# A change to a kernel

A Trainium2 kernel in Tile. Each change is traced through the code before it is run; then its result is given, and at the end why.

## The inputs

From the reference program:

~~~python
kernel_name = 'mk_gnn_preln_d1_gnn_r8_57709c'
_drawn_inputs = setup_inputs
def setup_inputs(seed: int=0):
    np.random.seed(seed)
    _w = jnp.asarray
    def _rec_inputs():
        import jax
        import jax.numpy as jnp
        _gk = jax.random.key(seed)
        x = -0.0003713 + 1 * jax.random.normal(jax.random.fold_in(_gk, 1), (12500, 128), jnp.float32)
        src = jax.random.randint(jax.random.fold_in(_gk, 2), (200000,), 0, 12500, jnp.int32)
        dst = jax.random.randint(jax.random.fold_in(_gk, 3), (200000,), 0, 12500, jnp.int32)
        _o = jnp.argsort(dst, stable=True)
        src = src[_o]
        dst = dst[_o]
        return (x, src, dst)
    x, src, dst = _rec_inputs()
    def _L0_gnn_setup():
        import jax, jax.numpy as jnp
        import numpy as np
        N, E, D, H = (12500, 75000, 128, 512)
        key = jax.random.key(seed)
        ks = jax.random.split(key, 9)
        s = 0.05
        return {'z': jax.random.normal(ks[0], (N, D), dtype=jnp.float32), 'edge_index': jax.random.randint(ks[1], (2, E), 0, N, dtype=jnp.int64), 'Wg': jax.random.normal(ks[2], (D, D), dtype=jnp.float32) * s, 'Ws': jax.random.normal(ks[3], (D, D), dtype=jnp.float32) * s, 'bg': jnp.zeros((D,), dtype=jnp.float32), 'W1': jax.random.normal(ks[4], (D, H), dtype=jnp.float32) * s, 'b1': jnp.zeros((H,), dtype=jnp.float32), 'W2': jax.random.normal(ks[5], (H, H), dtype=jnp.float32) * s, 'b2': jnp.zeros((H,), dtype=jnp.float32), 'W3': jax.random.normal(ks[6], (H, D), dtype=jnp.float32) * s, 'b3': jnp.zeros((D,), dtype=jnp.float32)}
    _L0_gnn_all = _L0_gnn_setup()
    _L0_gnn_in = {k: v for k, v in _L0_gnn_all.items() if k in ('Wg', 'Ws', 'bg', 'W1', 'b1', 'W2', 'b2', 'W3', 'b3')}
    del _L0_gnn_all
    return {'x': x, 'src': src, 'dst': dst, 'L0_gnn_Wg': _L0_gnn_in['Wg'], 'L0_gnn_Ws': _L0_gnn_in['Ws'], 'L0_gnn_bg': _L0_gnn_in['bg'], 'L0_gnn_W1': _L0_gnn_in['W1'], 'L0_gnn_b1': _L0_gnn_in['b1'], 'L0_gnn_W2': _L0_gnn_in['W2'], 'L0_gnn_b2': _L0_gnn_in['b2'], 'L0_gnn_W3': _L0_gnn_in['W3'], 'L0_gnn_b3': _L0_gnn_in['b3']}
def setup_inputs(seed=0):
    import zlib
    import numpy as np
    out = dict(_drawn_inputs(seed))
    spreads = {'L0_gnn_bg': (0.0, 0.1),
     'L0_gnn_b1': (0.0, 0.1),
     'L0_gnn_b2': (0.0, 0.1),
     'L0_gnn_b3': (0.0, 0.1)}
    factors = {}
    for name, (base, spread) in spreads.items():
        noise = np.random.default_rng([zlib.crc32(name.encode()), seed]).standard_normal(out[name].shape)
        drawn = base * np.exp(spread * noise) if base else spread * noise
        out[name] = jnp.asarray(drawn.astype(out[name].dtype))
    for name, factor in factors.items():
        out[name] = (out[name] * factor).astype(out[name].dtype)
    return out
~~~

## The kernel

This version passes the check below. Parts that the changes do not touch are left out, as marked.

~~~python
from contextlib import ExitStack
import concourse.bass as bass
import concourse.tile as tile
from concourse import mybir
from concourse._compat import with_exitstack
F32 = mybir.dt.float32
BF16 = mybir.dt.bfloat16
I32 = mybir.dt.int32
U8 = mybir.dt.uint8
AF = mybir.ActivationFunctionType
ALU = mybir.AluOpType
AX = mybir.AxisListType
PSUM = bass.MemoryType.PSUM
P = 128
EPS = 1e-5
CPR = 16
BLK = 512
PIECE = 10
GRP = 8
NRAW = 10
RAW0 = 256
STEP = 112
AHEAD = 26
LATE, SOON = 28, 14
LEAD = 24
QUICK = 1312
SPREAD = 8
BEHIND = 2
EVERY = 4
AT = 3
SHARES = 75, 90
FROM, ENDS = 30, (1480, 1540)
MARGIN = 28
SUMS_AT, BANK = 1 << 25, 2048
AHEAD_OF_USE = 2
EDGE_BANK = 7
TOGETHER = 4
LOADS = 16
TAB_AT = 17728
WINDOWS = ((0, 144), (1496, 88), (1536, 56), (1552, 40))
W_RAW = 160
W = 24
W_MAX = max(W_RAW, *(w for _, w in WINDOWS))
TILE_EVERY = 14
PAST = 255
MAY_BE_OFF = 240
SEEN = 656
TOLD = 14
EARLY, WINDOW_BUFS = 5, 6
NCOPY = 4
GPIECE = 16
GAHEAD = 3
def windowed(ctx, tc, x, src, dst, Wg, Ws, bg, W1, b1, W2, b2, W3, b3, out, flag):
    nc = tc.nc
    N, D = x.shape
    (E,) = src.shape
    H = W1.shape[1]
    HM = H // P
    NT = -(-N // P)
    NP = NT * P
    ROW = CPR * P
    NROW = -(-E // ROW)
    FULL = E // ROW
    REST = E - FULL * ROW
    NCH = -(-E // P)
    LAST = E - (NCH - 1) * P
    NCOL = NROW * CPR
# ... lines 68 to 71 left out
    def raw(c):
        return RAW0 <= c < RAW1 and (c - RAW0) % STEP < GRP
    def first(w, span=per):
        return (span - w) // 2
    def window(c):
        if raw(c):
            return per * (c - c % GRP) + first(W_RAW, per * GRP), W_RAW
        w = [w for c0, w in WINDOWS if c0 <= c][-1]
        return per * c + first(w), w
# ... lines 81 to 94 left out
    for c in slots:
        shares = [n / k * (c < end) for n, k, end in zip(SHARES, within, ENDS)]
        owed = [o + n for o, n in zip(owed, [*shares, 1 - sum(shares)])]
        kind = max(range(3), key=lambda k: owed[k])
# ... lines 99 to 101 left out
    apart = sum(lanes, [])
    blocks, n = [], 0
    for w in [BLK] * (N // BLK - 1) + [BLK // 2] + [P] * 2 + [P - 16]:
        blocks.append((n, w))
        n += w
    blocks.append((n, N - n))
    assert 0 < N - n <= P
    reach = [[] for _ in blocks]
    for c in range(NCH):
        lo, w = window(c)
        for b, (n, m) in enumerate(blocks):
            if lo < n + m and lo + w > n:
                reach[b].append(c)
    across = [[c for c in reach[b] if c in reach[b + 1]] for b in range(len(blocks) - 1)] + [[]]
    inside = [[c for c in cs if c not in across[b] and (b == 0 or c not in across[b - 1])] for b, cs in enumerate(reach)]
    assert all(sum(c in cs for cs in across + inside) == 1 for c in range(NCH))
    def edge_span(b):
        spans = [window(c) for c in across[b]]
        return min(lo for lo, _ in spans), max(lo + w for lo, w in spans)
    CYCLE = BLK // per
    evenly = [b for b in range(len(blocks) - 1) if (b + 1) * BLK == blocks[b + 1][0]]
    edge_from = min((c - CYCLE * b for b in evenly for c in across[b]), default=0)
    edge_long = max((c - CYCLE * b for b in evenly for c in across[b]), default=0) - edge_from + 1
    SPOTS = range(CPR, max(across[evenly[-1]]) // CPR * CPR + CPR)
    def origin(b, at_edge):
        if at_edge:
            return blocks[b + 1][0] - BLK // 2 if b in evenly else edge_span(b)[0]
        return blocks[b][0]
    for b, (n, m) in enumerate(blocks):
        for at_edge, cs in enumerate((inside[b], across[b])):
            for c in cs:
                if c in SPOTS and not raw(c):
                    assert at_edge == ((c - edge_from) % CYCLE < edge_long) and (not at_edge or b in evenly)
                    assert at_edge or n == b * BLK
    dram = ctx.enter_context(tc.tile_pool(name="dram", bufs=1, space=bass.MemoryType.DRAM))
    const = ctx.enter_context(tc.tile_pool(name="const", bufs=1))
    raws = ctx.enter_context(tc.tile_pool(name="raws", bufs=1))
    rows_in = ctx.enter_context(tc.tile_pool(name="rows_in", bufs=AHEAD))
    ps_c = ctx.enter_context(tc.tile_pool(name="ps_c", bufs=1, space=PSUM))
    ps_a = ctx.enter_context(tc.tile_pool(name="ps_a", bufs=2, space=PSUM))
    ps_m = ctx.enter_context(tc.tile_pool(name="ps_m", bufs=4, space=PSUM))
    ps_b = ctx.enter_context(tc.tile_pool(name="ps_b", bufs=1, space=PSUM))
    rsrc = const.tile([P, NRAW, GRP], I32, name="rsrc")
    rdst = const.tile([P, NRAW, GRP], I32, name="rdst")
# ... lines 146 to 149 left out
    setup = tc.tile_pool(name="setup", bufs=1)
    sp = setup.__enter__()
    jp = sp.tile([P, P], I32, name="jp")
    nc.gpsimd.iota(jp, pattern=[[1, P]], base=0, channel_multiplier=-1)
    lane_i = sp.tile([P, W_MAX], I32, name="lane_i")
    nc.gpsimd.iota(lane_i, pattern=[[1, W_MAX]], base=0, channel_multiplier=0)
    chunk_i = sp.tile([NROW, CPR], I32, name="chunk_i")
    nc.gpsimd.iota(chunk_i, pattern=[[1, CPR]], base=0, channel_multiplier=CPR)
    cycle_i = sp.tile([NROW, CPR], I32, name="cycle_i")
    nc.gpsimd.iota(cycle_i, pattern=[[1, CPR]], base=CYCLE - edge_from, channel_multiplier=CPR)
    raw_i = sp.tile([P, NRAW], I32, name="raw_i")
    nc.gpsimd.iota(raw_i, pattern=[[per * STEP, NRAW]], base=window(RAW0)[0], channel_multiplier=0)
    raw_rows = []
    for g in range(NRAW):
        t = raws.tile([P, GRP, D], F32, name=f"raw{g}")
# ... lines 165 to 170 left out
    ident = const.tile([P, P], F32, name="ident")
    nc.vector.tensor_scalar(ident, jp, 0.0, None, op0=ALU.is_equal)
    eps = const.tile([P, 1], F32, name="eps")
    nc.vector.memset(eps, EPS)
    shared = ps_c.tile([P, BLK], F32, name="shared")
# ... lines 176 to 178 left out
    nc.vector.tensor_copy(lane, lane_i)
    def flat(t):
        return t.rearrange("p a b -> p (a b)")
    htab = dram.tile([NP, D], F32, name="htab")
    bytes_at = dram.tile([ahead_of + NROW * ROW + past_end], U8, name="bytes_at")
    tab = const.tile([P, NP], F32, name="tab")
    scol = const.tile([P, NCOL], I32, name="scol")
    places = const.tile([NROW, CPR // EVERY, P], I32, name="places")
    dloc = const.tile([P, NCOL], F32, name="dloc")
    partner = const.tile([P, NROW, CPR // EVERY], F32, name="partner")
    OHS = 5
    oh_bufs = [const.tile([P, GRP, W], F32, name=f"oh{i}") for i in range(OHS)]
    near = const.tile([P, NRAW, GRP], F32, name="near")
    degs = const.tile([P, NT], F32, name="degs")
    found = const.tile([P, NT], F32, name="found")
    firsts = const.tile([NROW, CPR], F32, name="firsts")
    bases = const.tile([NROW, CPR], I32, name="bases")
    spots = const.tile([NROW, CPR], I32, name="spots")
    zeros = const.tile([P, P], BF16, name="zeros")
    nc.vector.memset(zeros, 0.0)
    begins = const.tile([1, NT], I32, name="begins")
    parity = const.tile([P, 2], F32, name="parity")
    for i in range(2):
        nc.vector.tensor_scalar(parity[:, i : i + 1], jp[:, :1], -1.0, float(i * P), op0=ALU.mult, op1=ALU.add)
    def spread(f, k):
        return f[:, :, None].to_broadcast([P, k, D])
    def centre(pool, xt, k, stats, bufs=2):
        nc.vector.tensor_reduce(stats[:, 0], xt, AX.X, ALU.add)
        nc.vector.scalar_tensor_tensor(xt, spread(stats[:, 0], k), -1.0 / D, xt, op0=ALU.mult, op1=ALU.add)
        sq = (pool.tile([P, PIECE, D], F32, name="sq") if bufs > 1 else pool.tile([P, GRP, W_RAW], F32, name="ohr", bufs=1)[:, :, :D])[:, :k]
        if bufs > 1:
            nc.scalar.activation(sq, xt, AF.Square)
        else:
            nc.vector.tensor_tensor(sq, xt, xt, op=ALU.mult)
        nc.vector.tensor_reduce(stats[:, 1], sq, AX.X, ALU.add)
    def factors(stats):
        nc.scalar.activation(stats[:, 1], stats[:, 1], AF.Sqrt, bias=eps, scale=1.0 / D)
        nc.vector.reciprocal(stats[:, 1], stats[:, 1])
    def scale(h, xt, k, stats):
        nc.vector.scalar_tensor_tensor(h, xt, 0.0, spread(stats[:, 1], k), op0=ALU.max, op1=ALU.mult)
    with tc.tile_pool(name="ln", bufs=2) as ln:
        def indices(name, a, pad, keep):
            r = sp.tile([NROW, ROW], I32, name="idx_raw")
# ... lines 222 to 233 left out
            else:
                r8 = sp.tile([NROW, ROW], U8, name="r8")
# ... lines 236 to 238 left out
                past = sp.tile([1, max(ahead_of, past_end)], U8, name="past")
# ... lines 240 to 242 left out
            rf = sp.tile([NROW, ROW], F32, name="idx_f")
            nc.vector.tensor_copy(rf, r)
            if name == "dst":
                by_chunk = rf.rearrange("r (q p) -> r q p", p=P)
                nc.vector.tensor_copy(firsts, by_chunk[:, :, 0])
                base = sp.tile([NROW, CPR], F32, name="base")
                nc.vector.tensor_tensor(base, firsts, lo, op=ALU.max)
                nc.vector.tensor_tensor(base, base, hi, op=ALU.min)
                nc.vector.tensor_copy(bases, base)
                in_bank = []
                for shift, span, add in (
                    (BLK, 2 * BLK, SUMS_AT + BANK), (BLK // 2, BLK, SUMS_AT + EDGE_BANK * BANK)
                ):
                    i = sp.tile([NROW, CPR], I32, name=f"in_bank{len(in_bank)}")
                    nc.vector.tensor_scalar(i, base, float(shift), None, op0=ALU.add)
                    nc.vector.tensor_scalar(i, i, span - 1, None, op0=ALU.bitwise_and)
                    f = sp.tile([NROW, CPR], F32, name=f"in_bank_f{len(in_bank)}")
# ... lines 260 to 263 left out
                at_edge = sp.tile([NROW, CPR], F32, name="at_edge")
# ... lines 265 to 268 left out
                nc.vector.tensor_tensor(
                    by_chunk, by_chunk, base[:, :, None].to_broadcast([NROW, CPR, P]), op=ALU.subtract
                )
            for q0 in range(0, CPR, 4):
                p = ps_m.tile([P, 4, P], F32, name="pm")
                for q in range(4):
                    nc.tensor.transpose(p[:, q, :NROW], rf[:, (q0 + q) * P : (q0 + q + 1) * P], ident[:NROW, :NROW])
                keep(q0, p[:, :, :NROW].rearrange("p q r -> p r q"))
            if name == "dst":
                firsts_of = sp.tile([NROW, CPR // EVERY, P], F32, name="firsts_of")
                nc.vector.memset(firsts_of[:, :, : P // 2], -1.0)
                nc.vector.tensor_copy(firsts_of[:, :, P // 2 :], by_chunk[:, AT::EVERY, : P // 2])
                p = ps_m.tile([P, 4, P], F32, name="pm")
                for q in range(CPR // EVERY):
                    nc.tensor.transpose(p[:, q, :NROW], firsts_of[:, q, :], ident[:NROW, :NROW])
                nc.vector.tensor_copy(partner, p[:, : CPR // EVERY, :NROW].rearrange("p q r -> p r q"))
        def by_row(t):
            return t.rearrange("p (r q) -> p r q", q=CPR)
        def keep_src(q0, p):
            nc.vector.tensor_copy(by_row(scol)[:, :, q0 : q0 + 4], p)
        def keep_dst(q0, p):
            nc.vector.tensor_copy(by_row(dloc)[:, :, q0 : q0 + 4], p)
        pieces = [(0, 4), (4, PIECE - 4)] + [(t, min(PIECE, NT - t)) for t in range(PIECE, NT, PIECE)]
        for i, (t0, k) in enumerate(pieces):
            xt = ln.tile([P, PIECE, D], F32, name="xt", bufs=3)
            whole = min(N - t0 * P, k * P) // P
            rest = min(N - t0 * P, k * P) - whole * P
            if rest:
                nc.vector.memset(xt[:, whole, :], 0.0)
            nc.sync.dma_start(xt[:, :whole, :], x[t0 * P : (t0 + whole) * P, :].rearrange("(t p) d -> p t d", p=P))
            if rest:
                nc.sync.dma_start(xt[:rest, whole, :], x[(t0 + whole) * P : N, :])
            if i == 1:
                indices("src", src, 0, keep_src)
            stats = ps_a.tile([P, BLK], F32, name="agg")[:, : 2 * k].rearrange("p (s t) -> p s t", s=2)
# ... lines 304 to 306 left out
            h = ln.tile([P, PIECE, D], F32, name="h", bufs=2)
            scale(h[:, :k], xt, k, stats)
            nc.sync.dma_start(htab[t0 * P : (t0 + k) * P, :].rearrange("(t p) d -> p t d", p=P), h[:, :k])
            for a in range(0, k, 4):
                n = min(4, k - a)
                p = ps_m.tile([P, 4, P], F32, name="pm")
                for t in range(n):
                    nc.tensor.transpose(p[:, t, :], h[:, a + t, :], ident)
                nc.scalar.copy(tab[:, (t0 + a) * P : (t0 + a + n) * P], p[:, :n, :].rearrange("p t n -> p (t n)"))
        number = sp.tile([NROW, CPR], F32, name="number")
        nc.vector.tensor_copy(number, chunk_i)
        lo, hi, more = (sp.tile([NROW, CPR], F32, name=n) for n in ("lo", "hi", "more"))
# ... lines 319 to 325 left out
        nc.vector.tensor_scalar(lo, lo, 0.0, None, op0=ALU.max)
        nc.vector.tensor_scalar(hi, hi, float(N - W), None, op0=ALU.min)
        indices("dst", dst, pad_dst, keep_dst)
        steps = dloc[:, RAW0:RAW1].rearrange("p (u k) -> p u k", k=STEP)
        nc.vector.tensor_copy(near, steps[:, :, :GRP])
        nc.vector.tensor_tensor(
            steps[:, :, :GRP], rdst, raw_i[:, :, None].to_broadcast([P, NRAW, GRP]), op=ALU.subtract
        )
    setup.__exit__(None, None, None)
    wg = const.tile([P, D], F32, name="wg")
    nc.scalar.dma_start(wg, Wg)
    ws = const.tile([P, D], F32, name="ws")
    nc.scalar.dma_start(ws, Ws)
    w1 = const.tile([P, H], F32, name="w1")
    nc.scalar.dma_start(w1, W1)
    w2 = const.tile([P, HM, H], F32, name="w2")
    nc.scalar.dma_start(w2, W2.rearrange("(k p) f -> p k f", p=P))
    w3 = const.tile([P, HM, D], F32, name="w3")
    nc.scalar.dma_start(w3, W3.rearrange("(k p) f -> p k f", p=P))
    bgc = const.tile([P, 1], F32, name="bgc")
    nc.scalar.dma_start(bgc, bg.rearrange("(p o) -> p o", o=1))
    b1c = const.tile([P, HM], F32, name="b1c")
    b2c = const.tile([P, HM], F32, name="b2c")
    for m in range(HM):
        nc.scalar.dma_start(b1c[:, m : m + 1], b1[m * P : (m + 1) * P].rearrange("(p o) -> p o", o=1))
        nc.scalar.dma_start(b2c[:, m : m + 1], b2[m * P : (m + 1) * P].rearrange("(p o) -> p o", o=1))
    b3c = const.tile([P, 1], F32, name="b3c")
    nc.scalar.dma_start(b3c, b3.rearrange("(p o) -> p o", o=1))
    first_only = const.tile([P, 2], F32, name="first_only")
    nc.vector.memset(first_only[:, :1], -1.0)
    nc.vector.memset(first_only[:, 1:], 0.0)
    both_first = const.tile([P, 2], F32, name="both_first")
    nc.vector.memset(both_first[:, :1], 1.0)
    nc.vector.memset(both_first[:, 1:], 0.0)
    ident_ones = const.tile([P, 1], F32, name="ident_ones")
    nc.vector.memset(ident_ones, 1.0)
    ed = ctx.enter_context(tc.tile_pool(name="ed", bufs=3))
    ml = ctx.enter_context(tc.tile_pool(name="ml", bufs=2))
    rows_t, ohs, acc = {}, {}, {}
    class pe:
        def matmul(*a, **k):
            tc.keep_in_program_order(nc.tensor.matmul(*a, **k))
        def transpose(*a, **k):
            tc.keep_in_program_order(nc.tensor.transpose(*a, **k))
    def sp_dma(*a):
        tc.keep_in_program_order(nc.sync.dma_start(*a))
    def gather(c):
        r = rows_in.tile([P, D], F32, name="rows")
        nc.gpsimd.indirect_dma_start(
            out=r, out_offset=None, in_=htab,
            in_offset=bass.IndirectOffsetOnAxis(ap=scol[:, c : c + 1], axis=0),
        )
        rows_t[c] = r
    def offsets(lane, c, p0):
        r, q = divmod(c, CPR)
        kind = (mybir.EngineType.Activation, mybir.EngineType.DVE)[lane]
        loads, vs = nc.values_load_multi_w_load_instructions(
            places[r : r + 1, q // EVERY, p0 : p0 + LOADS], engines=[kind], min_val=TAB_AT,
            max_val=TAB_AT + (N - 1) * 4,
            skip_runtime_bounds_check_because="src holds rows of x, as the indirect DMAs take it to",
        )
        for ld in loads:
            if lane and last:
                tc.add_manual_dep(
# ... lines 390 to 396 left out
    def two(lane, c, p0):
        by_pair = columns[c].rearrange("p (t i) -> p i t", t=2)
        at_v = dict(offsets(lane, c, p0))
        for p in range(p0, p0 + LOADS, 2):
            a, b = (tab[:, bass.ds((at_v[q] - TAB_AT) // 4, 1)] for q in (p, p + 1))
            yield p, by_pair[:, p // 2], a, b
    def column_copies():
        for c in lanes[0]:
            columns[c] = ed.tile([P, P], F32, name="cols1", bufs=4)
            for p0 in range(0, P, LOADS):
                for p, to, a, b in two(0, c, p0):
                    act.activation(to, both_first, AF.Identity, bias=b, scale=a)
                    if (p + 2) % TOGETHER == 0:
                        yield
    def column_pairs():
        for c in lanes[1]:
            columns[c] = ed.tile([P, P], F32, name="cols2", bufs=6)
            for p0 in range(0, P, LOADS):
                for p, to, a, b in two(1, c, p0):
                    last[:] = [tc.keep_in_program_order(nc.vector.scalar_tensor_tensor(
                        to, first_only, a, b.to_broadcast([P, 2]), op0=ALU.mult, op1=ALU.subtract
                    ))]
                yield
    def turn(c):
        pt, both = ps_m.tile([P, 4, P], F32, name="pm"), columns.pop(c)
        pe.transpose(pt[:, 0, :], both, ident)
        r = ed.tile([P, D], F32, name="turned", bufs=6)
        act.activation(r, pt[:, 0, :], AF.Copy, scale=-1.0 if c in lanes[0] else 1.0)
        rows_t[c] = r
    class act:
        def activation(*a, **k):
            tc.keep_in_program_order(nc.scalar.activation(*a, **k))
        def copy(*a):
            tc.keep_in_program_order(nc.scalar.copy(*a))
    def raw_stats(i):
        return stats_raw[:, :, i * GRP : (i + 1) * GRP]
    def raw_scaled(i):
        h = raw_rows[i]
        scale(h, h, GRP, raw_stats(i))
        for j in range(GRP):
            rows_t[RAW0 + i * STEP + j] = h[:, j]
    nearby, newest = {}, []
    def onehot(g):
        k = min(GRP, NCH - g * GRP)
        is_raw = raw(g * GRP)
        w = W_RAW if is_raw else W
        oh = ed.tile([P, GRP, W_RAW], F32, name="ohr", bufs=1) if is_raw else oh_bufs[g % OHS]
        newest[:] = [nc.vector.tensor_tensor(
            oh[:, :k, :w], lane[:, None, :w].to_broadcast([P, k, w]),
            dloc[:, g * GRP : g * GRP + k][:, :, None].to_broadcast([P, k, w]), op=ALU.is_equal,
        )]
        for c in range(g * GRP, g * GRP + k):
            if c in lanes[0] or c in lanes[1]:
                r, q = divmod(c, CPR)
                nc.vector.scalar_tensor_tensor(
                    oh[:, c % GRP, :W], lane[:, :W], partner[:, r, q // EVERY : q // EVERY + 1], oh[:, c % GRP, :W],
# ... lines 453 to 455 left out
    def told_begins():
        less = flat(ed.tile([P, GRP, W_RAW], F32, name="ohr", bufs=1)).bitcast(U8)
        less = less[:NROW, : NT * CPR].rearrange("r (t q) -> r t q", q=CPR)
        nc.vector.scalar_tensor_tensor(
            less, firsts[:, None, :].to_broadcast([NROW, NT, CPR]), 1.0 / P,
            lane[:NROW, :NT, None].to_broadcast([NROW, NT, CPR]), op0=ALU.mult, op1=ALU.is_lt,
        )
        many = degs[:NROW, :]
        nc.vector.tensor_reduce(many, less, AX.X, ALU.add)
        p = flat(ps_m.tile([P, 4, P], F32, name="pm"))
        pe.matmul(p[:1, :NT], ident_ones[:NROW], many, start=True, stop=True)
        nc.vector.tensor_scalar(begins, p[:1, :NT], float(P), float(ahead_of - P - MAY_BE_OFF), op0=ALU.mult, op1=ALU.add)
    told = {}
    def seen(t):
# ... lines 470 to 478 left out
        w = ed.tile([P, SEEN], U8, name="nearby", bufs=WINDOW_BUFS)
        at_v = bytes_at[bass.ds(told.pop(t), (P - 1) * each + SEEN)]
        sp_dma(w, bass.AP(tensor=at_v.tensor, offset=at_v.offset, ap=[[each, P], [1, SEEN]]))
        nearby[t] = w
    def tallied(t):
# ... lines 484 to 487 left out
        if newest:
            tc.add_manual_dep(
# ... lines 490 to 496 left out
    def checked():
# ... lines 498 to 501 left out
        ext = const.tile([P, 2, k], F32, name="ext")
        nc.vector.memset(ext, 0.0)
        for i, (part, w) in enumerate(parts):
# ... lines 505 to 510 left out
        worst = const.tile([P, 2], F32, name="worst")
# ... lines 512 to 514 left out
    def outside(worst):
        k = N - (NT - 1) * P
        nc.vector.tensor_reduce(worst[:, 1:], found[:, : NT - 1], AX.X, ALU.add)
        nc.vector.tensor_tensor(worst[:k, 1:], worst[:k, 1:], found[:k, NT - 1 :], op=ALU.add)
        p = flat(ps_m.tile([P, 4, P], F32, name="pm"))
        pe.matmul(p[:1, :2], ident_ones, worst, start=True, stop=True)
        missed = const.tile([1, 1], F32, name="missed")
        nc.vector.tensor_scalar(missed, p[:1, 1:2], float(E), None, op0=ALU.not_equal)
        nc.vector.tensor_tensor(flag, p[:1, :1], missed, op=ALU.max)
    rds = {}
    def count(b):
        n, m = blocks[b]
        t0, t1 = n // P, -(-(n + m) // P)
        dg = flat(ps_m.tile([P, 4, P], F32, name="pm"))
        for t in range(t0, t1):
            pe.transpose(dg[:, (t - t0) * P : (t - t0 + 1) * P], degs[:, t : t + 1].to_broadcast([P, P]), ident)
        rd = ml.tile([P, BLK], F32, name="rd", bufs=2)
        act.copy(rd[:, :m], dg[:, n - t0 * P : n - t0 * P + m])
        rds[b] = rd
    edge = {}
    places_of = {}
    def fetch(c):
        r, q = divmod(c, CPR)
        k = next((i for i in range(q, CPR) if raw(r * CPR + i) or r * CPR + i == NCH), CPR)
        least, most = (SUMS_AT, SUMS_AT + 8 * BANK - 4) if c in SPOTS else (0, N - W)
        loads, vs = nc.values_load_multi_w_load_instructions(
            (spots if c in SPOTS else bases)[r : r + 1, q:k], engines=[mybir.EngineType.PE], min_val=least, max_val=most,
            skip_runtime_bounds_check_because="brought between its ends on VectorE",
        )
        for ld in loads:
            tc.keep_in_program_order(ld)
        places_of.update(enumerate(vs, c))
    def fetch_ahead(c):
        for d in range(1, AHEAD_OF_USE + 1):
            if c + d < NCH and not raw(c + d) and c + d not in places_of:
                fetch(c + d)
                return
    def place(c, b, at_edge, a0, a1):
        o = origin(b, at_edge)
        lo, w = window(c)
        if raw(c):
            return slice(max(lo, a0) - o, min(lo + w, a1) - o), slice(max(lo, a0) - lo, min(lo + w, a1) - lo)
        if c not in places_of:
            fetch(c)
        most = min(lo + w, a1) - W
        least = min(max(lo, a0), most)
        at_v = places_of.pop(c)
        if c in SPOTS:
            first_at = SUMS_AT + BANK * (EDGE_BANK if at_edge else 2 - b % 2)
            at_v = at_v.with_bounds(
                min_val=first_at + 4 * (least - o), max_val=first_at + 4 * (most - o), guaranteed_mod_val=0, out_of_modulus=4
            )
            return bass.ds((at_v - first_at) // 4, W), slice(0, W)
        return bass.ds(at_v.with_bounds(min_val=least, max_val=most) - o, W), slice(0, W)
    def cleared(pool, name, w, at=0):
        t = pool.tile([P, BLK], F32, name=name)
        pe.matmul(
            t[:, at : at + w], zeros, zeros[:, :1].to_broadcast([P, w]), start=True, stop=False, skip_group_check=True
        )
        return t
    def add(c):
        rows, oh = rows_t.pop(c), ohs[c // GRP][:, c % GRP]
        b = min(b for b, cs in enumerate(reach) if c in cs)
        n, m = blocks[b]
        if c in across[b]:
            e0, e1 = edge_span(b)
            if c == across[b][0]:
                edge[b] = cleared(ps_b, "edge", e1 - e0, e0 - origin(b, True))
            to, of = place(c, b, True, e0, e1)
            pe.matmul(
                edge[b][:, to], rows, oh[:, of], start=False, stop=(c == across[b][-1]), skip_group_check=True
            )
            if c == across[b][-1]:
                sums = ed.tile([P, 288], F32, name="sums", bufs=4)
                e = e0 - origin(b, True)
                act.copy(sums[:, : e1 - e0], edge.pop(b)[:, e : e + e1 - e0])
                edges[b] = sums
            return
        if b not in acc:
            acc[b] = cleared(ps_a, "agg", m)
        to, of = place(c, b, False, n, n + m)
        pe.matmul(
            acc[b][:, to], rows, oh[:, of], start=False, stop=(c == inside[b][-1]), skip_group_check=True
        )
    edges = {}
    def merged(b, mT):
        n, m = blocks[b]
        rd = rds.pop(b)
        parts = []
        if inside[b]:
            spans = [window(c) for c in inside[b]]
            parts.append((max(min(lo for lo, _ in spans), n), min(max(lo + w for lo, w in spans), n + m), acc[b], n))
        for e in (b - 1, b):
            if e >= 0 and across[e]:
                e0, e1 = edge_span(e)
                parts.append((max(e0, n), min(e1, n + m), edges[e], e0))
        cuts = sorted({a for a0, a1, _, _ in parts for a in (a0, a1)})
        for a0, a1 in zip(cuts, cuts[1:]):
# ... lines 613 to 618 left out
            nc.vector.tensor_tensor(out, s, rd[:, a0 - n : a1 - n], op=ALU.mult)
    xss, stores = {}, []
    def own_part(b):
        n0, n = blocks[b]
        whole = n // P
        if n == BLK:
            xb = ml.tile([P, BLK // P, D], F32, name="xb")
        else:
            xb = ml.tile([P, -(-n // P), D], F32, name=f"xs{b}", bufs=1)
        if whole:
            sp_dma(xb[:, :whole, :], x[n0 : n0 + whole * P, :].rearrange("(t p) d -> p t d", p=P))
        if n > whole * P:
            sp_dma(xb[: n - whole * P, whole, :], x[n0 + whole * P : n0 + n, :])
        xss[b] = xb
    mTs, h0s, h1s, h2s, h3s = {}, {}, {}, {}, {}
    def costs(b):
        n = blocks[b][1]
        return n, 4 * (n / 2400 + 0.003), 0.5 + n / 1200 + (BEHIND if at < lanes[0][-1] else 0)
    def wide(b):
        return (P, 2) if blocks[b][1] <= P else (BLK, 1)
    def mean(b):
        n, mm, hop = costs(b)
        yield 0, 0
        size, bufs = wide(b)
        mTs[b] = ml.tile([P, size], F32, name=f"mT_{size}", bufs=bufs)
        merged(b, mTs[b])
    def part0(b):
        n, mm, hop = costs(b)
        n0 = blocks[b][0]
        yield mm, 0
        p0 = flat(ps_m.tile([P, 4, P], F32, name="pm"))
        pe.matmul(p0[:, :n], ws, tab[:, n0 : n0 + n], start=True, stop=False)
        yield mm, n / 90
        pe.matmul(p0[:, :n], wg, mTs.pop(b)[:, :n], start=False, stop=True)
        size, bufs = wide(b)
        h0s[b] = ml.tile([P, size], F32, name=f"h0_{size}", bufs=bufs)
        act.activation(h0s[b][:, :n], p0[:, :n], AF.Relu, bias=bgc)
    def part1(b, spread):
        n, mm, hop = costs(b)
        size, bufs = wide(b)
        h0, h1s[b] = h0s.pop(b), ml.tile([P, HM, size], F32, name=f"h1_{size}", bufs=bufs)
        for m in range(HM):
            if spread and m > 1:
                yield 0, 0
            yield mm, hop if m == 0 else 0
            p1 = flat(ps_m.tile([P, 4, P], F32, name="pm"))
            pe.matmul(p1[:, :n], w1[:, m * P : (m + 1) * P], h0[:, :n], start=True, stop=True)
            act.activation(h1s[b][:, m, :n], p1[:, :n], AF.Tanh, bias=b1c[:, m : m + 1])
    def part2(b):
        n, mm, hop = costs(b)
        size, bufs = wide(b)
        if n == BLK:
            own_part(b)
        h1, h2s[b] = h1s.pop(b), ml.tile([P, HM, size], F32, name=f"h2_{size}", bufs=bufs)
        for m in range(HM):
            p2 = flat(ps_m.tile([P, 4, P], F32, name="pm"))
            for kk in range(HM):
                yield mm, hop if m == 0 and kk == HM - 1 else 0
                pe.matmul(
                    p2[:, :n], w2[:, kk, m * P : (m + 1) * P], h1[:, kk, :n], start=(kk == 0), stop=(kk == HM - 1)
                )
            act.activation(h2s[b][:, m, :n], p2[:, :n], AF.Tanh, bias=b2c[:, m : m + 1])
    def part3(b):
        n, mm, hop = costs(b)
        h2 = h2s.pop(b)
        p3 = flat(ps_m.tile([P, 4, P], F32, name="pm"))
        for kk in range(HM):
            yield mm, hop if kk == HM - 1 else 0
            pe.matmul(p3[:, :n], w3[:, kk, :], h2[:, kk, :n], start=(kk == 0), stop=(kk == HM - 1))
        size, bufs = wide(b)
        h3s[b] = ml.tile([P, size], F32, name=f"h3_{size}", bufs=bufs)
        act.activation(h3s[b][:, :n], p3[:, :n], AF.Identity, bias=b3c)
    def part4(b):
        n0, (n, mm, hop) = blocks[b][0], costs(b)
        k, whole = -(-n // P), n // P
        rest = n - whole * P
        xb, h3 = xss.pop(b), h3s.pop(b)
        yield k * 0.25, hop
        po = ps_m.tile([P, BLK // P, P], F32, name="pm")
        for t in range(k):
            r = min(P, n - t * P)
            pe.matmul(po[:r, t, :], h3[:, t * P : t * P + r], ident, start=True, stop=True, skip_group_check=True)
        o = ml.tile([P, BLK // P, D], F32, name="o")
        if whole:
            nc.vector.tensor_tensor(o[:, :whole], po[:, :whole], xb[:, :whole], op=ALU.add)
            stores.append((at, out[n0 : n0 + whole * P, :].rearrange("(t p) d -> p t d", p=P), o[:, :whole, :]))
        if rest:
            nc.vector.tensor_tensor(o[:rest, whole], po[:rest, whole], xb[:rest, whole], op=ALU.add)
            stores.append((at, out[n0 + whole * P : n0 + n, :], o[:rest, whole, :]))
    def one_by_one(*parts):
        for part in parts:
            yield from part()
    def layers(b, prev, older):
        part = lambda f, *a: lambda: f(*a)
        of = lambda block, *parts: [] if block is None else [part(f, block) for f in parts]
        if reach[b][-1] + LEAD < QUICK:
            return one_by_one(
                part(mean, b), *of(older, part3), part(part0, b), *of(prev, part2), *of(older, part4),
                part(part1, b, True),
            )
        return one_by_one(
            *of(older, part3), *of(prev, part2), *of(older, part4), *of(prev, part3, part4),
            part(mean, b), part(part0, b), part(part1, b, False), *of(b, part2, part3, part4),
        )
    order = [c for c in range(NCH) if not raw(c) and c not in apart]
    def load_times(lane):
        use = [sum(o < c for o in order) for c in lanes[lane]]
        if not use:
            return
        step = (use[-1] - use[0]) // max(1, len(use) - 1)
        use = [max(FROM - 46 + MARGIN, use[0] - step), *use]
        some = LOADS if lane else TOGETHER
        for i in range(len(lanes[lane])):
            for k in range(P // some):
                yield max(FROM - 30, use[i] + (use[i + 1] - use[i]) * k * some // P - (MARGIN + GRP if lane else MARGIN))
    loading = [
        (loads, list(load_times(i))) for i, loads in enumerate((column_copies(), column_pairs()))
# ... lines 736 to 740 left out
    def store(upto):
        while stores and stores[0][0] <= upto:
            sp_dma(*stores.pop(0)[1:])
    def soonest():
        two = work[: 2 if len(work) > 1 and work[1][3] < work[0][3] and work[0][4] else 1]
        return min(two, key=lambda w: max(w[2], now), default=None)
    def go_on(w):
        nonlocal now
        if w:
            now = max(now, w[2]) + w[1]
            w[1:4] = *next(w[0], (None, 0)), w[3] + 1
            w[2] += now
            if w[1] is None:
                work.remove(w)
# ... lines 755 to 760 left out
    for c in range(NCH):
        g = c // GRP
        at = c
        store(c - (SOON if c >= QUICK else LATE))
        if c % GRP == 0 and g + 2 < ngrp:
            onehot(g + 2)
# ... lines 767 to 774 left out
        if c % (GRP // 2) == 0 and g + 2 < ngrp:
            copies, times = loading[1]
            while times and times[0] <= behind:
                times.pop(0)
                next(copies, 0)
        while c % GRP == GRP // 2 and counted < len(blocks) and reach[counted][-1] // GRP <= g + (c >= QUICK):
            count(counted)
            counted += 1
# ... lines 783 to 785 left out
        if not raw(c) and c not in apart:
            behind += 1
            copies, times = loading[0]
            while times and times[0] <= behind:
                times.pop(0)
                next(copies, 0)
            while turns and turns[0][0] <= behind:
                turn(turns.pop(0)[1])
        if c >= QUICK:
            there = 7.5 + 1.251 * (NRAW * GRP + order.index(c)) if c not in apart else 0
            if c == QUICK:
                now = there - SPREAD
# ... lines 798 to 800 left out
        add(c)
        lead = LEAD if c < QUICK else 2
        if done < len(blocks) and (c - lead if across[done] else c) >= reach[done][-1]:
            quick = reach[done][-1] + LEAD >= QUICK
            prev, older = (i if i >= 0 and reach[i][-1] + LEAD < QUICK else None for i in (done - 1, done - 2))
            older = None if quick and prev is None else older
            work.append([layers(done, prev, older), 0, 0, 0, quick and blocks[done][1] <= P])
            done += 1
        if c % TILE_EVERY == 1 and c // TILE_EVERY < NT:
# ... lines 810 to 814 left out
        if c < QUICK:
            if c % 2 == 0:
                go_on(work[0] if work else None)
                fetch_ahead(c)
        if c == QUICK:
            for b, (_, n) in enumerate(blocks):
                if n < BLK:
                    own_part(b)
    while soonest():
        go_on(soonest())
        store(NCH)
def general(ctx, tc, x, src, dst, Wg, Ws, bg, W1, b1, W2, b2, W3, b3, out):
    nc = tc.nc
    N, D = x.shape
    (E,) = src.shape
    H = W1.shape[1]
    HM = H // P
    assert D == P and H % P == 0
    NT = -(-N // P)
    NP = NT * P
    TAIL = N - (NT - 1) * P
    NR = NP + P
    ROW = CPR * P
    NROW = -(-E // ROW)
    FULL = E // ROW
    REST = E - FULL * ROW
    NGROUP = -(-E // (NCOPY * P))
    assert NROW <= P and NT <= P and TAIL < P and REST
    dram = ctx.enter_context(tc.tile_pool(name="g_dram", bufs=1, space=bass.MemoryType.DRAM))
    const = ctx.enter_context(tc.tile_pool(name="g_const", bufs=1))
    keep = ctx.enter_context(tc.tile_pool(name="g_keep", bufs=1))
    htab = dram.tile([NP, D], F32, name="htab")
    agg = [dram.tile([NR, D], F32, name=f"agg{j}") for j in range(NCOPY)]
    jp = const.tile([P, P], I32, name="jp")
    nc.gpsimd.iota(jp, pattern=[[1, P]], base=0, channel_multiplier=-1)
    ident = const.tile([P, P], F32, name="ident")
    nc.vector.tensor_scalar(ident, jp, 0.0, None, op0=ALU.is_equal)
    before = const.tile([P, P], F32, name="before")
    nc.vector.tensor_scalar(before, jp, 0.0, None, op0=ALU.is_lt)
    lane_i = const.tile([P, P], I32, name="lane_i")
    nc.gpsimd.iota(lane_i, pattern=[[1, P]], base=0, channel_multiplier=0)
    lane = const.tile([P, P], BF16, name="lane")
    nc.vector.tensor_copy(lane, lane_i)
    spare_i = const.tile([P, 1], I32, name="spare_i")
    nc.gpsimd.iota(spare_i, pattern=[[1, 1]], base=NP, channel_multiplier=1)
    spare = const.tile([P, 1], F32, name="spare")
    nc.vector.tensor_copy(spare, spare_i)
    eps = const.tile([P, 1], F32, name="eps")
# ... lines 863 to 865 left out
    for i, (t0, nt) in enumerate(pieces):
        xt = keep.tile([P, nt, D], F32, name=f"x{i}")
# ... lines 868 to 875 left out
    cols_pool = tc.tile_pool(name="g_cols", bufs=1)
    cols = cols_pool.__enter__()
    setup = tc.tile_pool(name="g_setup", bufs=1)
    sp = setup.__enter__()
    raw = {}
    for name, a, pad in (("src", src, 0), ("dst", dst, N)):
        r = sp.tile([NROW, ROW], I32, name=f"{name}_raw")
# ... lines 883 to 889 left out
    wg = const.tile([P, D], F32, name="wg")
    nc.scalar.dma_start(wg, Wg)
    ws = const.tile([P, D], F32, name="ws")
    nc.scalar.dma_start(ws, Ws)
    w1 = const.tile([P, H], F32, name="w1")
    nc.scalar.dma_start(w1, W1)
    w2 = const.tile([P, HM, H], F32, name="w2")
    nc.scalar.dma_start(w2, W2.rearrange("(k p) f -> p k f", p=P))
    w3 = const.tile([P, HM, D], F32, name="w3")
    nc.scalar.dma_start(w3, W3.rearrange("(k p) f -> p k f", p=P))
    bgc = const.tile([P, 1], F32, name="bgc")
    nc.scalar.dma_start(bgc, bg.rearrange("(p o) -> p o", o=1))
    b1c = const.tile([P, HM], F32, name="b1c")
    b2c = const.tile([P, HM], F32, name="b2c")
# ... lines 904 to 906 left out
    b3r = const.tile([P, D], F32, name="b3r")
    nc.scalar.dma_start(b3r, bass.AP(tensor=b3.tensor, offset=b3.offset, ap=[[0, P], [1, D]]))
    ZC = NR * D // P // 9
    zero = sp.tile([P, ZC], F32, name="zero")
    nc.gpsimd.memset(zero, 0.0)
    for j in range(NCOPY):
        flat = agg[j].rearrange("(p r) d -> p (r d)", p=P)
# ... lines 914 to 916 left out
    NCOL = NROW * CPR
    dcol = cols.tile([P, NROW, CPR], F32, name="dcol")
    scol = cols.tile([P, NROW, CPR], I32, name="scol")
    ps_tr = tc.tile_pool(name="g_ps_tr", bufs=2, space=PSUM)
    pst = ps_tr.__enter__()
    for name, col in (("src", scol), ("dst", dcol)):
        rf = sp.tile([NROW, ROW], F32, name=f"{name}_f", tag="rf")
        nc.vector.tensor_copy(rf, raw[name])
        for q0 in range(0, CPR, 4):
            p = pst.tile([P, 4, P], F32, name="tr")
# ... lines 927 to 931 left out
    to_spare = cols.tile([P, NCOL], F32, name="to_spare")
    nc.vector.tensor_scalar(to_spare, dcol, -1.0, spare, op0=ALU.mult, op1=ALU.add)
    dint = sp.tile([P, NCOL], I32, name="dint")
    nc.vector.tensor_copy(dint, dcol)
    part = sp.tile([P, NCOL], I32, name="part")
    nc.vector.tensor_scalar(part, dint, P - 1, None, op0=ALU.bitwise_and)
    dlow = cols.tile([P, NCOL], BF16, name="dlow")
    nc.vector.tensor_copy(dlow, part)
    part2 = sp.tile([P, NCOL], I32, name="part2", tag="part")
    nc.vector.tensor_scalar(part2, dint, 7, None, op0=ALU.logical_shift_right)
    dhigh = cols.tile([P, NCOL], BF16, name="dhigh")
    nc.vector.tensor_copy(dhigh, part2)
    hT = []
    with tc.tile_pool(name="g_ln", bufs=2) as ln:
        for i, (t0, nt) in enumerate(pieces):
            st = ln.tile([P, GPIECE, 6], F32, name="st")
            mv = ln.tile([P, GPIECE, 2], F32, name="mv")
# ... lines 949 to 951 left out
            rstd = ln.tile([P, GPIECE], F32, name="rstd")
            shift = ln.tile([P, GPIECE], F32, name="shift")
# ... lines 954 to 958 left out
            h = ln.tile([P, GPIECE, D], F32, name="h")
# ... lines 960 to 964 left out
            ht = keep.tile([P, nt * P], F32, name=f"hT{i}")
            for a in range(0, nt, 4):
                k = min(4, nt - a)
                p = pst.tile([P, 4, P], F32, name="tr")
# ... lines 969 to 977 left out
    rdeg = keep.tile([P, NT], F32, name="rdeg")
    G = NCOPY
    with (
        tc.tile_pool(name="g_ed", bufs=2) as ed,
        tc.tile_pool(name="g_ed_in", bufs=GAHEAD + 1) as ed_in,
        tc.tile_pool(name="g_ps_b", bufs=2, space=PSUM) as ps_b,
        tc.tile_pool(name="g_ps_s", bufs=2, space=PSUM) as ps_s,
        tc.tile_pool(name="g_ps_d", bufs=1, space=PSUM) as ps_d,
    ):
        deg = ps_d.tile([P, NT], F32, name="deg")
        def gather(g):
            rows = ed_in.tile([P, G, D], F32, name="rows")
            for j in range(G):
                c = g * G + j
                nc.gpsimd.indirect_dma_start(
                    out=rows[:, j, :], out_offset=None, in_=htab,
                    in_offset=bass.IndirectOffsetOnAxis(ap=scol[:, c : c + 1], axis=0),
                )
            return rows
        def add(g, rows):
            cs = slice(g * G, (g + 1) * G)
            across = ps_b.tile([P, G, P], F32, name="across")
# ... lines 1000 to 1002 left out
            same = ed.tile([P, G, P], F32, name="same")
# ... lines 1004 to 1006 left out
            dup = ed.tile([P, G, P], F32, name="dup")
            nc.vector.tensor_tensor(dup, same, before[:, None, :].to_broadcast([P, G, P]), op=ALU.mult)
            cnt = ed.tile([P, G], F32, name="cnt")
            nc.vector.tensor_reduce(cnt, dup, AX.X, ALU.add)
            off = ed.tile([P, G], F32, name="off")
            nc.vector.scalar_tensor_tensor(off, cnt, 0.0, to_spare[:, cs], op0=ALU.is_gt, op1=ALU.mult)
            idx = ed.tile([P, G], I32, name="idx", bufs=4)
            nc.vector.tensor_tensor(idx, off, dcol[:, cs], op=ALU.add)
            sums = ps_s.tile([P, G, D], F32, name="sums")
            for j in range(G):
                nc.tensor.matmul(sums[:, j, :], same[:, j, :], rows[:, j, :], start=True, stop=True)
            sums_sb = ed.tile([P, G, D], F32, name="sums_sb", bufs=4)
# ... lines 1019 to 1024 left out
            low = ed.tile([P, G, P], BF16, name="low")
# ... lines 1026 to 1029 left out
            high = ed.tile([P, G, NT], BF16, name="high")
# ... lines 1031 to 1047 left out
    with (
        tc.tile_pool(name="g_ml_in", bufs=3) as ml_in,
        tc.tile_pool(name="g_ml", bufs=2) as ml,
        tc.tile_pool(name="g_ps_t", bufs=2, space=PSUM) as ps_t,
        tc.tile_pool(name="g_ps_m", bufs=4, space=PSUM) as ps_m,
        tc.tile_pool(name="g_ps_o", bufs=2, space=PSUM) as ps_o,
    ):
        for t0 in range(0, NT, 4):
# ... lines 1056 to 1058 left out
            parts = ml_in.tile([P, NCOPY, 4, D], F32, name="parts")
# ... lines 1060 to 1064 left out
            mean = ml.tile([P, 4, D], F32, name="mean")
            nc.vector.tensor_tensor(mean[:, :k], parts[:, 0, :k], parts[:, 1, :k], op=ALU.add)
            other = ml.tile([P, 4, D], F32, name="other")
# ... lines 1068 to 1072 left out
            pt = ps_t.tile([P, 4, P], F32, name="pt")
            for t in range(k):
                nc.tensor.transpose(pt[:, t, :], mean[:, t, :], ident)
            mT = ml.tile([P, 4 * P], F32, name="mT")
            nc.vector.tensor_copy(mT[:, :n], pt[:, :k, :].rearrange("p t n -> p (t n)"))
            p0 = ps_m.tile([P, 4 * P], F32, name="pm")
            nc.tensor.matmul(p0[:, :n], ws, hT[i][:, a * P : a * P + n], start=True, stop=False)
            nc.tensor.matmul(p0[:, :n], wg, mT[:, :n], start=False, stop=True)
            h0 = ml.tile([P, 4 * P], F32, name="h0")
            nc.scalar.activation(h0[:, :n], p0[:, :n], AF.Relu, bias=bgc)
            h1 = ml.tile([P, HM, 4 * P], F32, name="h1")
            for m in range(HM):
                p1 = ps_m.tile([P, 4 * P], F32, name="pm")
                nc.tensor.matmul(p1[:, :n], w1[:, m * P : (m + 1) * P], h0[:, :n], start=True, stop=True)
                nc.scalar.activation(h1[:, m, :n], p1[:, :n], AF.Tanh, bias=b1c[:, m : m + 1])
            h2 = ml.tile([P, HM, 4 * P], F32, name="h2")
            for m in range(HM):
                p2 = ps_m.tile([P, 4 * P], F32, name="pm")
# ... lines 1091 to 1096 left out
            po = ps_o.tile([P, 4, D], F32, name="po")
# ... lines 1098 to 1103 left out
            o = ml.tile([P, 4, D], F32, name="o")
# ... lines 1105 to 1112 left out
def gnn_kernel(ctx: ExitStack, tc: tile.TileContext, *args):
    nc = tc.nc
    keep = ctx.enter_context(tc.tile_pool(name="flags", bufs=1))
    flag = keep.tile([1, 1], I32, name="flag")
    with ExitStack() as inner:
        windowed(inner, tc, *args, flag)
    outside = nc.values_load(flag, min_val=0, max_val=P)
    with tc.If(outside > 0):
        with ExitStack() as inner:
            general(inner, tc, *args)
_INS = [
# ... lines 1124 to 1126 left out
_OUTS = [((12500, 128), "float32")]
def kernel(**inputs):
# ... lines 1129 to 1135 left out
    for name in _INS:
        a = _np.ascontiguousarray(inputs[name])
        arrays[f"in_{name}_dram"] = a
        args.append(nc.dram_tensor(f"in_{name}_dram", a.shape, _mybir.dt.from_np(a.dtype), kind="ExternalInput").ap())
    for i, (shape, dtype) in enumerate(_OUTS):
        dt = _mybir.dt.from_np(_np.dtype(dtype))
        args.append(nc.dram_tensor(f"out_{i}_dram", shape, dt, kind="ExternalOutput").ap())
# ... lines 1143 to 1148 left out
~~~

## The check

Each version is built for the chip and then run in the instruction-level simulator with its race detector on. The run must end, and the outputs must be finite and agree with the reference within bounds. A version can fail by a data race, a semaphore race, a deadlock, NaN or inf, wrong values, a read of memory that it has not written, or a refusal by the build. The simulator fills memory that was never written with NaN and refuses most reads of bytes that still belong to an earlier tile. Tile gives a tile its slot at its first write; tiles of one tag take their slots in the order in which the code first writes them, while other ready work may be reordered; a deadlock over slots is found when the kernel is built.

## Change 1, to the kernel above

~~~diff
--- before.py
+++ after.py
@@ -28,7 +28,7 @@
 BEHIND = 2
 EVERY = 4
 AT = 3
-SHARES = 75, 90
+SHARES = 74, 90
 FROM, ENDS = 30, (1480, 1540)
 MARGIN = 28
 SUMS_AT, BANK = 1 << 25, 2048
@@ -349,8 +349,8 @@
     for m in range(HM):
         nc.scalar.dma_start(b1c[:, m : m + 1], b1[m * P : (m + 1) * P].rearrange("(p o) -> p o", o=1))
         nc.scalar.dma_start(b2c[:, m : m + 1], b2[m * P : (m + 1) * P].rearrange("(p o) -> p o", o=1))
-    b3c = const.tile([P, 1], F32, name="b3c")
-    nc.scalar.dma_start(b3c, b3.rearrange("(p o) -> p o", o=1))
+    b3r = const.tile([P, D], F32, name="b3r")
+    nc.scalar.dma_start(b3r, bass.AP(tensor=b3.tensor, offset=b3.offset, ap=[[0, P], [1, D]]))
     first_only = const.tile([P, 2], F32, name="first_only")
     nc.vector.memset(first_only[:, :1], -1.0)
     nc.vector.memset(first_only[:, 1:], 0.0)
@@ -630,7 +630,7 @@
         if n > whole * P:
             sp_dma(xb[: n - whole * P, whole, :], x[n0 + whole * P : n0 + n, :])
         xss[b] = xb
-    mTs, h0s, h1s, h2s, h3s = {}, {}, {}, {}, {}
+    mTs, h0s, h1s, h2s = {}, {}, {}, {}
     def costs(b):
         n = blocks[b][1]
         return n, 4 * (n / 2400 + 0.003), 0.5 + n / 1200 + (BEHIND if at < lanes[0][-1] else 0)
@@ -679,25 +679,24 @@
                 )
             act.activation(h2s[b][:, m, :n], p2[:, :n], AF.Tanh, bias=b2c[:, m : m + 1])
     def part3(b):
-        n, mm, hop = costs(b)
-        h2 = h2s.pop(b)
-        p3 = flat(ps_m.tile([P, 4, P], F32, name="pm"))
-        for kk in range(HM):
-            yield mm, hop if kk == HM - 1 else 0
-            pe.matmul(p3[:, :n], w3[:, kk, :], h2[:, kk, :n], start=(kk == 0), stop=(kk == HM - 1))
-        size, bufs = wide(b)
-        h3s[b] = ml.tile([P, size], F32, name=f"h3_{size}", bufs=bufs)
-        act.activation(h3s[b][:, :n], p3[:, :n], AF.Identity, bias=b3c)
+        xb, k = xss[b], -(-blocks[b][1] // P)
+        yield 0, 0
+        nc.vector.tensor_tensor(xb[:, :k], xb[:, :k], b3r[:, None, :].to_broadcast([P, k, D]), op=ALU.add)
     def part4(b):
         n0, (n, mm, hop) = blocks[b][0], costs(b)
         k, whole = -(-n // P), n // P
         rest = n - whole * P
-        xb, h3 = xss.pop(b), h3s.pop(b)
-        yield k * 0.25, hop
-        po = ps_m.tile([P, BLK // P, P], F32, name="pm")
-        for t in range(k):
-            r = min(P, n - t * P)
-            pe.matmul(po[:r, t, :], h3[:, t * P : t * P + r], ident, start=True, stop=True, skip_group_check=True)
+        xb, h2 = xss.pop(b), h2s.pop(b)
+        for kk in range(HM):
+            yield k * 0.3, hop if kk == HM - 1 else 0
+            if kk == 0:
+                po = ps_m.tile([P, BLK // P, P], F32, name="pm")
+            for t in range(k):
+                r = min(P, n - t * P)
+                pe.matmul(
+                    po[:r, t, :], h2[:, kk, t * P : t * P + r], w3[:, kk, :],
+                    start=(kk == 0 and t == 0), stop=(kk == HM - 1), skip_group_check=True,
+                )
         o = ml.tile([P, BLK // P, D], F32, name="o")
         if whole:
             nc.vector.tensor_tensor(o[:, :whole], po[:, :whole], xb[:, :whole], op=ALU.add)
@@ -713,11 +712,10 @@
         of = lambda block, *parts: [] if block is None else [part(f, block) for f in parts]
         if reach[b][-1] + LEAD < QUICK:
             return one_by_one(
-                part(mean, b), *of(older, part3), part(part0, b), *of(prev, part2), *of(older, part4),
-                part(part1, b, True),
+                part(mean, b), *of(older, part3, part4), part(part0, b), *of(prev, part2), part(part1, b, True),
             )
         return one_by_one(
-            *of(older, part3), *of(prev, part2), *of(older, part4), *of(prev, part3, part4),
+            *of(older, part3, part4), *of(prev, part2, part3, part4),
             part(mean, b), part(part0, b), part(part1, b, False), *of(b, part2, part3, part4),
         )
     order = [c for c in range(NCH) if not raw(c) and c not in apart]
~~~

### Trace

1. The diff, hunk by hunk.
- `SHARES = 74, 90`: lane 0 takes a share of 74 chunks instead of 75; touches `lanes[0]`, `cols1`, the one-hot partner step.
- `b3c` [128,1] becomes `b3r` [128,128] fp32 in `const`, loaded by a broadcast DMA on the ScalarE queue.
- `h3s` is dropped, and with it the tags `h3_512` and `h3_128` in `ml`.
- `part3` loses four matmuls, a `pm` tile and an activation; it becomes one VectorE add over `xb[:, :k]`.
- `part4` forms h2ᵀ·W3 directly in `po` (tag `pm`, pool `ps_m`, 4 bufs), with `start` only on the first matmul.
- `layers` reorders the parts in both branches.

2. Shapes. N = 12500, `N // BLK - 1` = 23 blocks of 512 end at 11776. Then 256 (to 12032), 128 (12160), 128 (12288), `P - 16` = 112 (12400), and the remainder 100 (12500). Blocks 0 to 22 have n = 512, k = 4. Block 23 has n = 256, k = 2. Blocks 24 and 25 have n = 128, k = 1. Block 26 has n = 112, k = 1, whole = 0; block 27 has n = 100, k = 1, whole = 0.

3. `SHARES`. The `owed` loop hands each slot to lane 0, lane 1 or the gather path, so chunks only move between paths that each produce `rows_t[c]`. Lines 81 to 101, which form `slots`, `within` and `lanes`, are left out; nothing printed ties the value 75 to a buffer size.

4. `b3r`. The source pattern `[[0, P], [1, D]]` repeats 128 floats over 128 partitions. The Trainium skill, DMA: Bandwidth & Descriptors, states that a source may repeat while a destination must name each element once; the destination `b3r` is a plain tile. Both sides are fp32, so no cast is asked of the ScalarE queue. Space: `const` grows by 512 bytes less the padded `b3c`, while `h3_512` (2048 bytes) and `h3_128` (2 × 512 bytes) go from `ml`. The DMA writes all of `b3r` before `part3` reads it.

5. The new add in `part3`: `nc.vector.tensor_tensor(xb[:, :k], xb[:, :k], b3r[:, None, :].to_broadcast([P, k, D]), op=ALU.add)`. Both inputs are in SBUF and start at partition 0; the shapes are [128, k, 128]. Is `xss[b]` set in time? For n = 512, `part2` calls `own_part(b)` before its first yield, and `part2(b)` precedes `part3(b)` in every sequence. For n < 512, `own_part` runs at `c == QUICK` (1312). Block 23 starts at node 11776. With `CYCLE = BLK // per` and 1563 chunks over 12500 nodes, about 8 nodes fall to a chunk, so block 23 is reached near chunk 1472, after 1312. The entry exists.

6. Which bytes does that add read, and who writes them? `xb[:, :k]` spans all 128 partitions.
- Block 0: `sp_dma(xb[:, :whole, :], ...)` with whole = 4 writes [128, 4, 128]. Covered.
- Block 23: `xs23` is [128, 2, 128], whole = 2. Covered.
- Blocks 24, 25: whole = 1, k = 1. Covered.
- Block 26: `xs26` is [128, 1, 128]. `if whole:` is false. The only write is `sp_dma(xb[: n - whole * P, whole, :], ...)`, which is `xb[:112, 0, :]`. Partitions 112 to 127 stay unwritten.
- Block 27: the write is `xb[:100, 0, :]`; partitions 100 to 127 stay unwritten.
`own_part` is printed whole and holds no memset. The earlier `part4` read only `xb[:rest, whole]`, that is 112 and 100 partitions. The new add reads 16 × 512 bytes of `xs26` and 28 × 512 bytes of `xs27` that no instruction wrote under those names.

7. What lies in those bytes? The pool `ml` is opened after `setup.__exit__` and after the `ln` pool closes, so its range very probably overlaps tiles such as `jp`, `idx_raw`, `idx_f`, `xt` or `h`. `xs26` and `xs27` have `bufs=1` and their own tags, so no earlier trip of the same tag filled them. In an add like this one, bytes that still belong to an earlier tile are refused on read. Where a byte was never written at all it holds the NaN fill, and the later `po[:rest, whole] + xb[:rest, whole]` leaves these partitions out of `out`. The exact addresses cannot be formed from the printed lines. Block 26 is in the quick branch, `*of(b, part2, part3, part4)`, so this read is issued on every schedule.

8. The accumulation in `po`. The tile is [128, 4, 128] fp32, 2048 bytes a partition, one bank. For block 0: kk = 0, t = 0 has `start=True` and writes columns 0 to 127. The Trainium skill, PSUM — Partial Sum Buffer, states that such a matmul clears the written-bits of the whole bank on the quadrants it writes, and that later groups on disjoint columns may then go without the flag: they overwrite at first and add afterwards. So t = 1, 2, 3 at kk = 0 overwrite columns 128 to 511, and kk = 1 to 3 add. The warning concerns quadrants: t = 0 must cover those of the later t. For n = 512 and 256 every r is 128; for n = 112 and 100 only t = 0 exists, with r constant over kk. No second `start` lands in the bank, since other live `pm` tiles hold other banks. The sum is right.

9. Operands and values. lhsT is `h2[:, kk, t*P : t*P + r]`, [128, r]; rhs is `w3[:, kk, :]`, [128, 128]; the output is [r nodes, 128 features]. That is node-major, matching `xb`. For block 26, `h2_128` was written on `[:, m, :112]` and is read on `[:, kk, 0:112]`. The bias b3 enters once through `xb`, along the feature axis. Values agree with the old path.

10. Slots. `h2_512` has one buf and now lives until `part4`. First branch: `part4(older)` comes before `part2(prev)`, so h2 of b−2 is consumed before h2 of b−1 is written. Second branch: `part4(older)`, then `part2, part3, part4` of prev, then of b. `xb` has 2 bufs; that of b−2 is last read before `own_part(b−1)`. `po` is held over four yields, as `p3` was, with 4 `pm` bufs. Small blocks can interleave two at a time through `soonest`, with `h2_128` at 2 bufs; block 23 shares `h2_512` but its flag `blocks[done][1] <= P` is false, so it does not head a pair. No cycle appears. The removed activation carried only the wait for `h3`, which no longer exists.

11. Weighing. Steps 4, 8, 9 and 10 close. Step 6 does not: the add over `xb[:, :1]` for block 26 reads partitions 112 to 127 that the DMA never wrote, on every schedule, and block 27 repeats it. The likeliest outcome is a refused read of bytes still held by an earlier tile. A read of bytes that were never written ranks second. The forecast is a failure by a read of unwritten or stale memory.

Verdict before the run: it reads memory that it has not written, or goes out of bounds (chance of passing: 10 in 100).

### Result

The version read memory that it had not written, or went out of bounds.

~~~text
RuntimeError: Attempt to read data for sbuf tensor xs26_60409 (id: 1788) accessed memory that's potentially conflicting with
  - h_671 (line 307, id: 76)
~~~

## Trying a fix

Step 6 found this fault, and step 7 the refusal: `xs26_60409` (id 1788) is block 26's tile, and the conflicting `h_671` (id 76, line 307) is the setup tile `h`, whose bytes still fill partitions 112 to 127. The add must stop at the rows loaded, for block 27 too.

~~~diff
--- before.py
+++ after.py
@@ -680,7 +680,14 @@
             act.activation(h2s[b][:, m, :n], p2[:, :n], AF.Tanh, bias=b2c[:, m : m + 1])
     def part3(b):
-        xb, k = xss[b], -(-blocks[b][1] // P)
+        xb, n = xss[b], blocks[b][1]
+        whole = n // P
+        rest = n - whole * P
         yield 0, 0
-        nc.vector.tensor_tensor(xb[:, :k], xb[:, :k], b3r[:, None, :].to_broadcast([P, k, D]), op=ALU.add)
+        if whole:
+            nc.vector.tensor_tensor(
+                xb[:, :whole], xb[:, :whole], b3r[:, None, :].to_broadcast([P, whole, D]), op=ALU.add
+            )
+        if rest:
+            nc.vector.tensor_tensor(xb[:rest, whole], xb[:rest, whole], b3r[:rest], op=ALU.add)
     def part4(b):
         n0, (n, mm, hop) = blocks[b][0], costs(b)
~~~

The add now covers exactly what `own_part` loads: whole rows for blocks 0 to 25, 112 partitions for block 26 and 100 for block 27, the same slices that `part4` reads. No tile or yield is added, and each block still issues one add. The remaining risk is a second fault behind the first, in the accumulation of `po` or in the left-out use of `SHARES`; the trace closed the former, so a pass is likely. Chance of passing: 88 in 100.

The patched version passed the check.

The run confirms the cure in the simulator, not on a chip: the read ends at the loaded rows, so no added order quiets it, and nothing of the change is given up. `h` is not a tile of `setup`: the code has `h = ln.tile(...)`. Nor is the use of `SHARES` left out: `zip(SHARES, within, ENDS)` is printed; the lines that form `within` are not. Clearing the tile in `own_part` before its DMA could be another cure; it was not run.

## Why change 1 failed

The check refuses most reads of bytes that still belong to an earlier tile, this add's among them, whether or not the value reaches the output. Before the change `part4` read only `xb[:rest, whole]`, which matched the short DMA. By the code only the checker objects: the add stays inside its tile, and the stale partitions never reach `o[:rest, whole]` or `out`; a chip was not run.

The trace in hindsight. Step 6 decided it, by comparing the partitions that the add reads with those that the DMA writes. Two details prove false. Step 3 calls lines 81 to 101 left out, though lines 95 to 98, the head of the `owed` loop, are printed. Step 10 holds `po` over four yields, but `po` is made after the first yield, so it is held over three. Step 7 could not form the addresses; the message settles it for a stale tile, not NaN. Step 3 rested on left-out lines, and step 5 inferred about 8 for `per`, which is not printed. The patched version keeps `SHARES = 74, 90`, the single `start` in `po` and the new order of parts, so what steps 3, 8 and 10 conclude about them holds in the simulator.

To carry over. When a change adds or widens a read of a tile that may be loaded only in part, compare the bytes it reads with those written before it, for the short blocks by number. A rounded-up tile count over all partitions reads the tail, which for most reads, an add's among them, is a fault in the check unless something has written it under that tile's name.
